# A change to a kernel

A Trainium2 kernel in raw Bass. Each change is traced through the code before it is run; then its result is given, and at the end why.

## The inputs

The reference program's inputs, by name, type and shape:

~~~text
x: float32 [12500, 64]
src: int32 [400000]
dst: int32 [400000]
edge_type_64: int32 [400000]
edge_weight1: float32 [400000, 1]
L0_gnn_W1: float32 [128, 64]
L0_gnn_b1: float32 [64]
L0_gnn_W2: float32 [64, 64]
L0_gnn_b2: float32 [64]
L0_gnn_Wg: float32 [64, 64]
L0_gnn_bg: float32 [64]
L1_gnn_W_attn: float32 [64, 128]
L1_gnn_b_attn: float32 [64]
L1_gnn_w_out: float32 [64]
L2_gnn_W1: float32 [64, 64]
L2_gnn_as1: float32 [64]
L2_gnn_ad1: float32 [64]
L2_gnn_b1: float32 [64]
L2_gnn_bn_gamma: float32 [64]
L2_gnn_bn_beta: float32 [64]
L2_gnn_bn_mean: float32 [64]
L2_gnn_bn_var: float32 [64]
L2_gnn_W2: float32 [64, 64]
L2_gnn_as2: float32 [64]
L2_gnn_ad2: float32 [64]
L2_gnn_b2: float32 [64]
L3_gnn_basis: float32 [64, 64, 64]
L3_gnn_comp: float32 [64, 64]
L3_gnn_bias: float32 [64]
L3_gnn_res_w: float32 [64, 64]
L3_gnn_res_b: float32 [64]
L3_gnn_gamma: float32 [64]
L3_gnn_beta: float32 [64]
~~~

## The kernel

This version passes the check below. Parts that the changes do not touch are left out, as marked.

~~~python
from contextlib import ExitStack, contextmanager
# ... lines 2 to 7 stand in the diff
AX = mybir.AxisListType.X
P = 128
N = 12500
E = 400000
D = 64
R = 64
K = -(-N // P)
NP = P * K
L = E // P
T = 25
CH = L // T
RING = 3
# ... lines 20 to 23 left out
NSMP = L // T
# ... lines 25 to 32 left out
HALF = PART // 2
# ... lines 34 to 37 left out
def chunk_loop(eng, body):
    for j in range(HEAD):
        body(j, j % RING, j // RING)
    with eng.Fori(0, OUTER) as i:
        for v in range(RING):
            j = HEAD + v
            body(i * RING + j, j % RING, i + j // RING)
# ... lines 45 to 51 stand in the diff
            self.base += self.k
        self.j, self.per, self.k = j, per, 0
    def end_chunk(self):
        assert self.k == self.per, (self.k, self.per)
    def end_loop(self, chunks):
        self.base, self.j, self.k = self.base + chunks * self.per, None, 0
    def __call__(self, ins):
        self.k += 1
# ... lines 60 to 65 stand in the diff
def bc(ap, axis, shape):
    return ap.unsqueeze(axis).to_broadcast(shape)
def program(nc, x, src, dst, ety, ew, W, out):
    dram = lambda name, shape, dt=F32: nc.dram_tensor(name, shape, dt, kind="Internal").ap()
# ... lines 70 to 72 left out
    idx3_d = dram("idx3_d", [P, L], I32)
# ... lines 74 to 76 left out
    firstad_d = dram("firstad_d", [E, 1])
# ... lines 78 to 81 left out
    wr_d = dram("wr_d", [R, D * D])
    y_d = dram("y_d", [NP * R, D])
# ... lines 84 to 89 left out
    with ctx:
        ctx.enter_context(nc.allow_non_contiguous_dma(reason="columns of one element per partition"))
        def sb(c, name, shape, dt=F32):
            return c.enter_context(nc.sbuf_tensor(name, shape, dt))
# ... lines 94 to 103 left out
        def sem(name):
            scopes[-1].append(nc.alloc_semaphore(name))
            return scopes[-1][-1]
        def pool_dma_sem(name):
            return ctx.enter_context(nc.semaphore(name))
        bank = [ctx.enter_context(nc.psum_tensor(f"bank{i}", [P, 512], F32)) for i in range(8)]
        x_sb = sb(ctx, "x_sb", [P, K, D])
        ident = sb(ctx, "ident", [P, P])
# ... lines 112 to 114 left out
        cont = sb(ctx, "cont", [P, L])
# ... lines 116 to 125 left out
        with phase() as c:
            dst_i = sb(c, "dst_i", [P, L], I32)
            dstf = sb(c, "dstf", [P, L])
            prev0_i = sb(c, "prev0_i", [P, 1], I32)
            prev0 = sb(c, "prev0", [P, 1])
            src_i = sb(c, "src_i", [P, L], I32)
            ety_i = sb(c, "ety_i", [P, L], I32)
            zeros = sb(c, "zeros", [P, 6435])
# ... lines 134 to 146 left out
            lastq = sb(c, "lastq", [P, 1])
            valid = sb(c, "valid", [P, 1])
            trash_i = sb(c, "trash_i", [P, 1], I32)
            s_x0, s_x, s_dst, s_src, s_zero, s_iota, s_mask = (sem(n) for n in (
# ... lines 151 to 159 stand in the diff
            def _(sp):
                sp.dma_start(dst_i[:, :], dst_c).then_inc(s_dst, 16)
                sp.wait_ge(s_iota, 1)
                sp.dma_start(prev0_i[1:P, :], dst_c[0:P - 1, L - 1:L]).then_inc(s_dst, 16)
# ... lines 164 to 167 left out
                sp.wait_ge(s_i3, 1)
                sp.dma_start(idx3_d[:, :], src_i[:, :]).then_inc(s_i3d, 16)
                sp.wait_ge(s_st, 1)
                sp.dma_start(start_d.rearrange("(p k) f -> p (k f)", k=K), start[:, :]).then_inc(s_std, 16)
                sp.wait_ge(s_std, 16)
                sp.dma_start(end[0:P - 1, K - 1:K], start_d.rearrange("(p k) f -> p (k f)", k=K)[1:P, 0:1])\
                    .then_inc(s_en, 16)
                sp.wait_ge(s_la, 1)
                sp.dma_start(nodes(last_d), last_i[:, :]).then_inc(s_lad, 16)
                sp.wait_ge(s_i3d, 16)
            @block.scalar
            def _(act):
                xv = x_sb[:, :, :].rearrange("p k f -> p (k f)")
# ... lines 181 to 184 left out
                act.dma_start(xv[126:127, :], rows(126, 127)).then_inc(s_x, 16)
                rest = N - 127 * K
                act.dma_start(xv[127:128, 0:rest * D],
                              x[127 * K:N, :].rearrange("(p k) f -> p (k f)", k=rest)).then_inc(s_x, 16)
# ... lines 189 to 198 stand in the diff
                step = Steps(pool, s_mask)
                pool.iota(nid_i[:, :], [[1, K]], base=0, channel_multiplier=K)
                pool.iota(hi_i[:, :], [[0, 1]], base=L, channel_multiplier=L)
                pool.iota(trash_i[:, :], [[0, 1]], base=NP, channel_multiplier=1)
                pool.memset(prev0_i[:, :], -1).then_inc(s_iota, 1)
                step(pool.memset(ident[:, :], 0.0))
# ... lines 205 to 207 left out
                step(pool.affine_select(out=ident[:, :], in_=ident[:, :], compare_op=ALU.not_equal, fill=1.0,
# ... lines 209 to 214 left out
                for a in range(ACCS):
                    pool.dma_start(acc_d[a].rearrange("(p q) f -> p (q f)", p=P), zeros[:, :])\
                        .then_inc(acc_landed[a], 16)
                pool.wait_ge(s_smpd, 16)
                pool.wait_ge(s_b1, 1)
                for k in range(K):
                    pool.indirect_dma_start(
                        out=big[:, k * NSMP:(k + 1) * NSMP], out_offset=None, in_=smp_d,
                        in_offset=bass.IndirectOffsetOnAxis(ap=blk_i[:, k:k + 1], axis=0)).then_inc(s_g1, 16)
                pool.wait_ge(s_b2, 1)
                runs = dst.rearrange("(a b) -> a b", b=T)
                bigi = big[:, :].bitcast(I32)
                for k in range(K):
                    pool.indirect_dma_start(
                        out=bigi[:, k * T:(k + 1) * T], out_offset=None, in_=runs,
                        in_offset=bass.IndirectOffsetOnAxis(ap=blk_i[:, k:k + 1], axis=0)).then_inc(s_g2, 16)
                pool.wait_ge(s_lad, 16)
                pool.indirect_dma_start(
                    out=lastq_i[:, :], out_offset=None, in_=last_d,
                    in_offset=bass.IndirectOffsetOnAxis(ap=dst_i[:, 0:1], axis=0)).then_inc(s_lq, 16)
# ... lines 235 to 237 left out
            def _(pe):
                pe.wait_ge(s_cast, 1)
                pe.wait_ge(s_mask, 7)
                pe.matmul(bank[0][:, 0:P], lhsT=dstf[:, 0:1].to_broadcast([P, P]), rhs=ident[:, :],
                          start=True, stop=True)
                pe.matmul(bank[1][:, 0:P], lhsT=dstf[:, L - 1:L].to_broadcast([P, P]), rhs=ident[:, :],
                          start=True, stop=True).then_inc(s_row, 1)
            @block.vector
            def _(dve):
                step = Steps(dve, sem("order_setup"))
                dve.memset(x_sb[:, :, :], 0.0).then_inc(s_x0, 1)
                dve.memset(zeros[:, :], 0.0).then_inc(s_zero, 1)
                dve.wait_ge(s_dst, 32)
                step(dve.tensor_copy(dstf[:, :], dst_i[:, :]))
                step(dve.tensor_copy(smp[:, :], dstf[:, 0:L:T]))
# ... lines 253 to 256 left out
                step(dve.tensor_tensor(cont[:, 1:L], dstf[:, 1:L], dstf[:, 0:L - 1], ALU.is_equal))
# ... lines 258 to 267 left out
                step(dve.tensor_scalar(blk[:, :], cnt[:, :], 1.0, 0.0, ALU.subtract, ALU.max))
                dve.tensor_copy(blk_i[:, :], blk[:, :]).then_inc(s_b1, 1)
# ... lines 270 to 273 left out
                step(dve.tensor_scalar(cnt[:, :], cnt[:, :], 1.0, 0.0, ALU.subtract, ALU.max))
                step(dve.scalar_tensor_tensor(blk[:, :], blk[:, :], float(NSMP), cnt[:, :], ALU.mult, ALU.add))
                dve.tensor_copy(blk_i[:, :], blk[:, :]).then_inc(s_b2, 1)
# ... lines 277 to 279 left out
                dve.scalar_tensor_tensor(src_i[:, :], src_i[:, :], float(R), ety_i[:, :], ALU.mult, ALU.add)\
                    .then_inc(s_i3, 1)
# ... lines 282 to 289 left out
                dve.tensor_copy(end[:, 0:K - 1], start[:, 1:K]).then_inc(s_st, 1)
                dve.wait_ge(s_en, 16)
                dve.wait_ge(s_st, 1)
                step(dve.tensor_tensor(nonempty[:, :], end[:, :], start[:, :], ALU.is_gt))
                step(dve.tensor_scalar(end[:, :], end[:, :], 1.0, 0.0, ALU.subtract, ALU.max))
                dve.tensor_copy(last_i[:, :], end[:, :]).then_inc(s_la, 1)
# ... lines 296 to 304 left out
        def projection(tag, c, h_in, w, bias, cols, tab, off):
            xT = [sb(c, f"{tag}_xT{b}", [D, 2, HALF // 2 * P]) for b in range(2)]
            s_t, s_cp, s_mm, s_o = (sem(f"{tag}_{n}") for n in ("turned", "turn_copied", "multiplied", "put"))
            per_bank = 512 // cols
            def turn(pe, g):
# ... lines 310 to 312 left out
                for u in range((k1 - k0) // 2):
                    last = pe.transpose(bank[g % 2][:, u * P:(u + 1) * P],
                                        h_in[:, k0 + 2 * u:k0 + 2 * u + 2, :].rearrange("p k f -> p (k f)"),
                                        ident[:, :])
                last.then_inc(s_t, 1)
            def copy(act, g):
                k0, k1 = HALVES[g]
                n = (k1 - k0) // 2 * P
                act.wait_ge(s_t, g + 1)
                if g >= 2:
                    act.wait_ge(s_mm, g - 1)
                act.activation(xT[g % 2][:, 0, 0:n], bank[g % 2][0:D, 0:n], ACT.Copy)
                act.activation(xT[g % 2][:, 1, 0:n], bank[g % 2][D:2 * D, 0:n], ACT.Copy).then_inc(s_cp, 1)
            def multiply(pe, g):
# ... lines 327 to 330 left out
                for k in range(k1 - k0):
                    o = bank[2 + 2 * (g % 2) + k // per_bank]
                    last = pe.matmul(o[:, k % per_bank * cols:(k % per_bank + 1) * cols],
                                     lhsT=xT[g % 2][:, k % 2, k // 2 * P:(k // 2 + 1) * P], rhs=w,
                                     start=True, stop=True)
                last.then_inc(s_mm, 1)
            def put(dve, step, g):
                k0, k1 = HALVES[g]
                dve.wait_ge(s_mm, g + 1)
                for n, k in enumerate(range(k0, k1, per_bank)):
# ... lines 341 to 344 left out
        def halves(q):
            return [g for g, (k, _) in enumerate(HALVES) if PARTS[q][0] <= k < PARTS[q][1]]
        def node_block(tag, collect=None, load=None, update=None, act_update=None, norm=False, proj=None):
            with phase() as c:
# ... lines 349 to 351 left out
                s_x, s_cen, s_sq, s_var, s_std, s_tab = (sem(f"{tag}_{n}") for n in (
# ... lines 353 to 358 left out
                def _(pool):
                    if collect is not None:
                        for q, (k0, k1) in enumerate(PARTS):
                            for k in range(k0, k1):
                                pool.indirect_dma_start(
                                    out=collect[:, k, :], out_offset=None, in_=state_d,
                                    in_offset=bass.IndirectOffsetOnAxis(ap=last_i[:, k:k + 1], axis=0))\
                                    .then_inc(s_all[q], 16)
                    if proj:
                        target, source = proj["scatter"]
                        for g, (k0, k1) in enumerate(HALVES):
                            pool.wait_ge(s_o, g + 1)
                            for k in range(k0, k1):
                                pool.indirect_dma_start(
                                    out=target, out_offset=bass.IndirectOffsetOnAxis(ap=first_i[:, k:k + 1], axis=0),
# ... lines 374 to 377 left out
                        pool.indirect_dma_start(
                            out=head[:, :], out_offset=None, in_=head_table,
                            in_offset=bass.IndirectOffsetOnAxis(ap=head_i[:, 0:1], axis=0)).then_inc(s_sc, 16)
# ... lines 381 to 402 left out
                def _(pe):
                    if proj:
                        for q in range(len(PARTS)):
                            pe.wait_ge(s_x, q + 1)
                            for g in halves(q):
                                turn(pe, g)
                            for g in halves(q):
                                multiply(pe, g)
                @block.scalar
                def _(act):
                    for q, (k0, k1) in enumerate(PARTS):
                        if act_update:
                            act_update(act, q, k0, k1)
                        if norm:
                            act.wait_ge(s_cen, q + 1)
                            act.activation(sq[:, 0:k1 - k0, :], x_sb[:, k0:k1, :], ACT.Square).then_inc(s_sq, 1)
                            act.wait_ge(s_var, q + 1)
                            act.activation(m[:, k0:k1], m[:, k0:k1], ACT.Sqrt).then_inc(s_std, 1)
                        if proj:
                            for g in halves(q):
                                copy(act, g)
                @block.vector
                def _(dve):
                    step = Steps(dve, sem(f"order_{tag}"))
# ... lines 427 to 433 left out
                    for q, (k0, k1) in enumerate(PARTS):
                        xq, mq = x_sb[:, k0:k1, :], m[:, k0:k1]
# ... lines 436 to 440 left out
                        if norm:
                            step(dve.tensor_reduce(mq, xq, AX, ALU.add))
                            step(dve.tensor_scalar(mq, mq, 1.0 / D, None, ALU.mult))
                            dve.tensor_tensor(xq, xq, bc(mq, 2, wide), ALU.subtract).then_inc(s_cen, 1)
# ... lines 445 to 449 left out
                            dve.wait_ge(s_std, q + 1)
# ... lines 451 to 456 left out
        def layernorm(dve, act, step, sq, m, s_var, s_std, part):
            if part == "act":
                act.wait_ge(s_var, 1)
                act.activation(m[:, :], m[:, :], ACT.Sqrt).then_inc(s_std, 1)
                return
            step(dve.tensor_reduce(m[:, :], x_sb[:, :, :], AX, ALU.add))
            step(dve.tensor_scalar(m[:, :], m[:, :], 1.0 / D, None, ALU.mult))
            step(dve.tensor_tensor(x_sb[:, :, :], x_sb[:, :, :], bc(m[:, :], 2, [P, K, D]), ALU.subtract))
            step(dve.tensor_tensor(sq, x_sb[:, :, :], x_sb[:, :, :], ALU.mult))
            step(dve.tensor_reduce(m[:, :], sq, AX, ALU.add))
            dve.tensor_scalar(m[:, :], m[:, :], 1.0 / D, LN_EPS, ALU.mult, ALU.add).then_inc(s_var, 1)
            dve.wait_ge(s_std, 1)
            step(dve.reciprocal(m[:, :], m[:, :]))
            step(dve.tensor_tensor(x_sb[:, :, :], x_sb[:, :, :], bc(m[:, :], 2, [P, K, D]), ALU.mult))
# ... lines 471 to 475 left out
        with phase() as c:
# ... lines 477 to 480 left out
            s_w, s_bz, s_t, s_tc, s_g = (sem(f"l0w_{n}") for n in ("loaded", "cleared", "turned", "copied", "product"))
            block = c.enter_context(nc.Block())
            @block.sync
            def _(sp):
                sp.dma_start(w_pair[:, 0:D], W["L0_gnn_W1"][0:D, :]).then_inc(s_w, 16)
                sp.dma_start(w_pair[:, D:2 * D], W["L0_gnn_W1"][D:2 * D, :]).then_inc(s_w, 16)
                sp.dma_start(w_ig[:, 0:D], W["L0_gnn_W2"]).then_inc(s_w, 16)
                sp.dma_start(wg[:, :], W["L0_gnn_Wg"]).then_inc(s_w, 16)
                sp.dma_start(b2c[:, :], W["L0_gnn_b2"].unsqueeze(1)).then_inc(s_w, 16)
                sp.dma_start(b2r[:, 0:D], W["L0_gnn_b2"].unsqueeze(0)).then_inc(s_w, 16)
                sp.dma_start(b2r[:, D:2 * D], W["L0_gnn_bg"].unsqueeze(0)).then_inc(s_w, 16)
                sp.dma_start(bias_pair[:, D:2 * D], bc(W["L0_gnn_b1"], 0, [P, D])).then_inc(s_w, 16)
            @block.tensor
            def _(pe):
                pe.wait_ge(s_w, 128)
                pe.transpose(bank[0][0:D, 0:D], w_ig[:, 0:D], ident[0:D, 0:D]).then_inc(s_t, 1)
                pe.matmul(bank[1][0:1, 0:D], lhsT=b2c[:, :], rhs=wg[:, :], start=True, stop=True).then_inc(s_t, 1)
                pe.wait_ge(s_tc, 1)
                pe.matmul(bank[2][0:D, 0:D], lhsT=w2T[:, :], rhs=wg[:, :], start=True, stop=True).then_inc(s_g, 1)
            @block.vector
            def _(dve):
                step = Steps(dve, sem("order_l0w"))
                step(dve.memset(bias_pair[:, 0:D], 0.0))
                dve.wait_ge(s_w, 128)
                dve.wait_ge(s_t, 2)
                dve.tensor_copy(w2T[:, :], bank[0][0:D, 0:D]).then_inc(s_tc, 1)
                step(dve.tensor_tensor(b2r[:, D:2 * D], b2r[:, D:2 * D], bank[1][0:1, 0:D], ALU.add))
                for g in range(GRP):
                    dve.tensor_copy(bias_ig[:, g, :], b2r[:, :])
                dve.wait_ge(s_g, 1)
                step(dve.tensor_copy(w_ig[:, D:2 * D], bank[2][0:D, 0:D]))
        head0 = sb(w0, "head0", [P, D])
        with phase() as c:
            tab = sb(c, "tab0", [P, K, 2 * D])
            node_block("pair", proj={
                "of": (x_sb, w_pair[:, 0:2 * D], bias_pair[:, :], 2 * D, tab, 0),
                "stores": [(tabB_d, D, 2 * D), (tabA_d, 0, D)],
                "scatter": (firstrows_d, lambda k: tab[:, k, D:2 * D]), "head": (head0, tabB_d)})
        with phase() as c:
# ... lines 520 to 534 left out
            earlier = sb(c, "earlier", [P, GRP, P])
# ... lines 536 to 548 left out
            def _(sp):
                def body(j, r, n):
                    sp.wait_ge(s_to, j + 1)
                    sp.dma_start(idx[r][:, :], src_c[:, bass.ds(j * T, T)]).then_inc(s_idx[r], 16)
                    sp.wait_ge(s_brf, j + 1)
                    sp.dma_start(Br[r][:, :, :].rearrange("p t f -> p (t f)"),
                                 first_v[:, bass.ds(j * (T * D), T * D)]).then_inc(s_br[r], 16)
                chunk_loop(sp, body)
            @block.gpsimd
            def _(pool):
                def gather(j, r, n, t):
                    pool.indirect_dma_start(
                        out=G[r][:, t, :], out_offset=None, in_=tabA_d,
                        in_offset=bass.IndirectOffsetOnAxis(ap=idx[r][:, t:t + 1], axis=0)).then_inc(s_g[r], 16)
# ... lines 563 to 587 left out
            def _(act):
# ... lines 589 to 595 left out
                def body(j, r, n):
                    act.wait_ge(s_br[r], n * 16 + 16)
                    hold(act, s_F, j + 1)
                    act.activation(BT[:, :, :].rearrange("p f t -> p t f"), Br[r][:, :, :], ACT.Copy).then_inc(s_brf, 1)
                    act.activation(keep[:, :, 1:T],
                                   bc(cont[:, bass.ds(j * T + 1, T - 1)], 1, [P, D, T - 1]), ACT.Copy).then_inc(s_bt, 1)
                    relu(j, 0)
                    for g, (t0, m) in enumerate(GROUPS):
# ... lines 604 to 613 left out
                        act.activation(sums[r][:, t0:t0 + m, :], psC, ACT.Copy).then_inc(s_Co, 1)
# ... lines 615 to 649 left out
            def _(dve):
                step = Steps(dve, sem("order_e0"))
# ... lines 652 to 703 left out
                def _(sp):
                    xv = x_sb[:, :, :].rearrange("p k f -> p (k f)")
                    rows = lambda a, b: out[a * K:b * K, :].rearrange("(p k) f -> p (k f)", k=K)
                    for a, b in ((0, 96), (96, 126), (126, 127)):
                        sp.dma_start(rows(a, b), xv[a:b, :]).then_inc(s_out, 16)
                    rest = N - 127 * K
                    sp.dma_start(out[127 * K:N, :].rearrange("(p k) f -> p (k f)", k=rest),
                                 xv[127:128, 0:rest * D]).then_inc(s_out, 16)
                    sp.wait_ge(s_out, 64)
        def segments(tag, kind, table, idx_src, head, wrow, fin):
            width = {"attn": ROW + D, "gat": ROW, "rel": D}[kind]
            chans = D if kind == "rel" else D + 1
            with phase() as c:
# ... lines 717 to 740 left out
                s_st = [sem(f"{tag}_rows_stored{r}") for r in range(RING)]
# ... lines 742 to 752 left out
                def _(sp):
                    if kind == "gat":
                        sp.dma_start(adst[:, :], firstad_d.rearrange("(p l) f -> p (l f)", p=P)).then_inc(s_ad, 16)
                    def body(j, r, n):
                        if since(j, RING):
                            sp.wait_ge(s_used, j - (RING - 1))
                        sp.dma_start(idx[r][:, :], idx_src[:, bass.ds(j * T, T)]).then_inc(s_idx[r], 16)
                        if kind == "rel":
                            sp.dma_start(norm[r][:, :], norm_v[:, bass.ds(j * T, T)]).then_inc(s_br[r], 16)
                        if kind == "attn":
                            if since(j, RING):
                                sp.wait_ge(s_turn, j - (RING - 1))
                            sp.dma_start(Br[r][:, :, :].rearrange("p t f -> p (t f)"),
                                         first_v[:, bass.ds(j * (T * D), T * D)]).then_inc(s_br[r], 16)
                    chunk_loop(sp, body)
                @block.gpsimd
                def _(pool):
                    def body(j, r, n):
                        hold(pool, s_idx[r], n * 16 + 16)
                        if since(j, RING):
                            hold(pool, s_used, j - (RING - 1))
                        for t in range(T):
                            pool.indirect_dma_start(
                                out=G[r][:, t, :], out_offset=None, in_=table,
                                in_offset=bass.IndirectOffsetOnAxis(ap=idx[r][:, t:t + 1], axis=0))\
                                .then_inc(s_g[r], 16)
                    chunk_loop(pool, body)
                @block.scalar
                def _(act):
                    act.wait_ge(s_ini, 1)
                    def body(j, r, n):
                        if kind == "attn":
# ... lines 785 to 787 left out
                            act.activation(BT[:, :, :].rearrange("p f t -> p t f"), Br[r][:, :, :], ACT.Copy)
                            act.activation(keep[:, :, 1:T],
                                           bc(cont[:, bass.ds(j * T + 1, T - 1)], 1, [P, D, T - 1]),
                                           ACT.Copy).then_inc(s_turn, 1)
# ... lines 792 to 797 left out
                        act.activation(decay[:, :, 1:T],
                                       bc(wd[:, 0, 1:T], 1, [P, chans, T - 1]), ACT.Copy).then_inc(s_dc, 1)
                        if since(j, RING):
                            act.wait_ge(s_st[r], n * 16)
                        act.wait_ge(s_O, j + 1)
                        act.activation(rows[r][:, :, 0:chans].rearrange("p t f -> p f t"), O[:, :, :], ACT.Copy)\
                            .then_inc(s_rows, 1)
                        if kind != "rel":
                            act.activation(rows[r][:, :, D + 1], top[:, 1:T + 1], ACT.Copy).then_inc(s_rows, 1)
                        act.wait_ge(s_rows, (j + 1) * (1 if kind == "rel" else 2))
                        act.dma_start(state_v[:, bass.ds(j * (T * ROW), T * ROW)],
                                      rows[r][:, :, :].rearrange("p t f -> p (t f)")).then_inc(s_st[r], 16)
                    chunk_loop(act, body)
                    for r in range(RING):
                        act.wait_ge(s_st[r], 16 * len(range(r, CH, RING)))
                @block.vector
                def _(dve):
                    step = Steps(dve, sem(f"order_{tag}"))
# ... lines 816 to 830 left out
                    def body(j, r, n):
                        step.chunk(j, {"attn": 11, "gat": 10, "rel": 3}[kind])
                        step(dve.tensor_scalar(contc[:, :], cont[:, bass.ds(j * T, T)], 1.0, None, ALU.mult))
# ... lines 834 to 847 left out
                        if kind == "gat":
                            step(dve.tensor_tensor(logit[:, :], adst[:, bass.ds(j * T, T)], G[r][:, :, D + 1],
# ... lines 850 to 856 left out
                        else:
                            if since(j, 1):
                                dve.wait_ge(s_rows, j * 2)
                            step(dve.tensor_scalar(reset[:, :], contc[:, :], 1.0, BIG, ALU.subtract, ALU.mult))
# ... lines 861 to 864 left out
                            step(dve.tensor_tensor(arg[:, 0, :], arg[:, 0, :], top[:, 1:T + 1], ALU.subtract))
                            dve.tensor_tensor(arg[:, 1, :], logit[:, :], top[:, 1:T + 1], ALU.subtract)\
# ... lines 867 to 889 left out
        def hand_on(tag, fin):
            with phase() as c:
# ... lines 892 to 897 left out
                s_row, s_d, s_ex, s_m, s_t, s_c, s_in, s_ab, s_eab, s_new = (
# ... lines 899 to 904 left out
                def _(pe):
                    pe.matmul(bank[0][:, 0:P], lhsT=fin[:, D + 1:ROW].to_broadcast([P, P]), rhs=ident[:, :],
                              start=True, stop=True).then_inc(s_row, 1)
                    pe.wait_ge(s_m, 1)
                    pe.transpose(bank[1][:, 0:P], ex[:, :], ident[:, :]).then_inc(s_t, 1)
                    pe.wait_ge(s_c, 1)
                    pe.matmul(bank[2][:, 0:D + 1], lhsT=exT[:, :], rhs=fin[:, 0:D + 1],
                              start=True, stop=True).then_inc(s_in, 1)
                @block.scalar
                def _(act):
                    act.wait_ge(s_d, 1)
                    act.activation(ex[:, :], t1[:, :], ACT.Exp).then_inc(s_ex, 1)
                    act.wait_ge(s_ab, 1)
                    act.activation(ab[:, :], ab[:, :], ACT.Exp).then_inc(s_eab, 1)
                @block.gpsimd
                def _(pool):
                    pool.indirect_dma_start(out=U[:, :], out_offset=None, in_=state_d,
                                            in_offset=bass.IndirectOffsetOnAxis(ap=lastq_i[:, 0:1], axis=0))\
                        .then_inc(s_u, 16)
                    pool.wait_ge(s_new, 1)
                    pool.indirect_dma_start(out=state_d,
                                            out_offset=bass.IndirectOffsetOnAxis(ap=fix_i[:, 0:1], axis=0),
                                            in_=U[:, :], in_offset=None,
                                            bounds_check=E - 1, oob_is_err=False).then_inc(s_fix, 16)
                    pool.wait_ge(s_fix, 16)
                @block.vector
                def _(dve):
                    step = Steps(dve, sem(f"order_{tag}"))
                    step(dve.tensor_scalar(t1[:, :], carryT[:, :], 1.0, BIG, ALU.subtract, ALU.mult))
# ... lines 934 to 936 left out
                    dve.tensor_scalar(t1[:, :], t1[:, :], tops[:, 0:1], None, ALU.subtract).then_inc(s_d, 1)
                    dve.wait_ge(s_ex, 1)
                    dve.tensor_tensor(ex[:, :], ex[:, :], carryT[:, :], ALU.mult).then_inc(s_m, 1)
                    dve.wait_ge(s_t, 1)
# ... lines 941 to 943 left out
                    step(dve.tensor_tensor(ab[:, 0:1], tops[:, 0:1], tops[:, 1:2], ALU.subtract))
                    dve.tensor_tensor(ab[:, 1:2], U[:, D + 1:ROW], tops[:, 1:2], ALU.subtract).then_inc(s_ab, 1)
# ... lines 946 to 951 left out
        with phase() as w:
# ... lines 953 to 958 left out
            with phase() as c:
                s_w, s_t = sem("l1w_loaded"), sem("l1w_turned")
                block = c.enter_context(nc.Block())
                @block.sync
                def _(sp):
                    sp.dma_start(w_raw[:, :], W["L1_gnn_W_attn"]).then_inc(s_w, 16)
                    sp.dma_start(bias1[:, D:2 * D], bc(W["L1_gnn_b_attn"], 0, [P, D])).then_inc(s_w, 16)
                    sp.dma_start(wout[:, :], bc(W["L1_gnn_w_out"], 0, [P, D])).then_inc(s_w, 16)
                @block.tensor
                def _(pe):
                    pe.wait_ge(s_w, 48)
                    pe.transpose(bank[0][0:D, 0:D], w_raw[:, 0:D], ident[0:D, 0:D])
                    pe.transpose(bank[0][0:D, D:2 * D], w_raw[:, D:2 * D], ident[0:D, 0:D]).then_inc(s_t, 1)
                @block.vector
                def _(dve):
                    dve.memset(bias1[:, 0:D], 0.0)
                    dve.wait_ge(s_t, 1)
                    dve.tensor_copy(w_attn[:, :], bank[0][0:D, 0:2 * D])
            with phase() as c:
# ... lines 978 to 987 left out
                def update(dve, step, q, k0, k1):
# ... lines 989 to 996 left out
                    step(dve.tensor_tensor(x_sb[:, k0:k1, :], x_sb[:, k0:k1, :], B[:, 0, 0:n, 0:D], ALU.add))
                def extra(dve, step, k0, k1):
                    step(dve.memset(tab[:, k0:k1, D:ROW], 1.0))
                    step(dve.tensor_copy(tab[:, k0:k1, 0:D], x_sb[:, k0:k1, :]))
                node_block("n0", load=load, update=update, norm=True, proj={
                    "of": (x_sb, w_attn[:, :], bias1[:, :], 2 * D, tab, ROW), "extra": extra,
# ... lines 1003 to 1006 left out
        with phase() as w:
# ... lines 1008 to 1016 left out
            with phase() as c:
# ... lines 1018 to 1021 left out
                def _(sp):
                    for i in range(2):
                        sp.dma_start(w2c[i][:, :], W[f"L2_gnn_W{i + 1}"]).then_inc(s_w, 16)
                    for n, t in rowsw.items():
                        sp.dma_start(t[:, :], bc(W[f"L2_gnn_{n}"], 0, [P, D])).then_inc(s_w, 16)
                @block.scalar
                def _(act):
                    act.wait_ge(s_v, 1)
                    act.activation(rowsw["bn_var"][:, :], rowsw["bn_var"][:, :], ACT.Sqrt).then_inc(s_s, 1)
                @block.vector
                def _(dve):
                    step = Steps(dve, sem("order_l2w"))
                    g, be, mu, va = (rowsw[f"bn_{n}"][:, :] for n in ("gamma", "beta", "mean", "var"))
                    dve.memset(zero_row[:, :], 0.0)
                    dve.wait_ge(s_w, 16 * 12)
                    dve.tensor_scalar(va, va, BN_EPS, None, ALU.add).then_inc(s_v, 1)
                    dve.wait_ge(s_s, 1)
                    step(dve.reciprocal(va, va))
                    step(dve.tensor_tensor(g, g, va, ALU.mult))
                    step(dve.tensor_tensor(mu, mu, g, ALU.mult))
                    step(dve.tensor_tensor(be, be, mu, ALU.subtract))
            def conv_tables(conv, h_in):
# ... lines 1044 to 1051 left out
                return {"of": (h_in, w2c[conv - 1][:, :], zero_row[:, :], D, tab, 0), "extra": extra,
                        "stores": [(tabS_d, None, ad), (tabH_d, 0, ROW)],
                        "scatter": (firstad_d, lambda k: ad[:, k:k + 1]), "head": (heads[conv - 1], tabS_d)}
            with phase() as c:
# ... lines 1056 to 1058 left out
                def update(dve, step, q, k0, k1):
# ... lines 1060 to 1066 left out
                    step(dve.tensor_tensor(x_sb[:, k0:k1, :], x_sb[:, k0:k1, :], z[:, 0:n, :], ALU.add))
                node_block("n1", collect=S, update=update, norm=True, proj=conv_tables(1, x_sb))
            for conv in (1, 2):
# ... lines 1070 to 1073 left out
                with phase() as c:
# ... lines 1075 to 1085 left out
                    def update(dve, step, q, k0, k1):
# ... lines 1087 to 1092 left out
                        step(dve.tensor_scalar(mm, ne, 1.0, BIG, ALU.subtract, ALU.mult))
# ... lines 1094 to 1096 left out
                        step(dve.tensor_tensor(a, o, t, ALU.subtract))
                        dve.tensor_tensor(b, mm, t, ALU.subtract).then_inc(s_ab, 1)
# ... lines 1099 to 1113 left out
                            step(dve.tensor_tensor(hq, hq, bc(rowsw["bn_beta"][:, :], 1, wide), ALU.add))
                        else:
                            xq = x_sb[:, k0:k1, :]
                            step(dve.scalar_tensor_tensor(xq, zz, 0.0, xq, ALU.max, ALU.add))
# ... lines 1118 to 1124 stand in the diff
            NB = R * D // 512
            with phase() as c:
                comp = sb(c, "comp", [R, R])
                compT = sb(c, "compT", [R, R])
# ... lines 1129 to 1134 stand in the diff
                @block.sync
                def _(sp):
                    sp.dma_start(comp[:, :], W["L3_gnn_comp"]).then_inc(s_w, 16)
                    sp.dma_start(basis[:, :], W["L3_gnn_basis"].rearrange("b i o -> b (i o)")).then_inc(s_w, 16)
                    sp.dma_start(res_raw[:, :], W["L3_gnn_res_w"]).then_inc(s_w, 16)
                    for n, t in rows3.items():
                        sp.dma_start(t[:, :], bc(W[f"L3_gnn_{n}"], 0, [P, D])).then_inc(s_w, 16)
                    sp.wait_ge(s_w, 16 * 7)
# ... lines 1143 to 1151 stand in the diff
                    pe.transpose(bank[0][0:R, 0:R], comp[:, :], ident[0:R, 0:R])
                    pe.transpose(bank[0][0:D, D:2 * D], res_raw[:, :], ident[0:D, 0:D]).then_inc(s_t, 1)
                    pe.wait_ge(s_tc, 2)
                    for q in range(NB):
                        pe.matmul(bank[q][0:R, :], lhsT=compT[:, :], rhs=basis[:, q * 512:(q + 1) * 512],
                                  start=True, stop=True).then_inc(s_mm, 1)
                @block.vector
                def _(dve):
                    dve.wait_ge(s_t, 1)
                    dve.tensor_copy(compT[:, :], bank[0][0:R, 0:R]).then_inc(s_tc, 1)
                    dve.tensor_copy(w_res[:, :], bank[0][0:D, D:2 * D]).then_inc(s_tc, 1)
# ... lines 1163 to 1177 stand in the diff
                def trips(eng, body):
                    for t in range(3):
                        body(t, t % 2, t // 2)
                    with eng.Fori(0, (TRIPS - 5) // 2) as i:
                        body(i * 2 + 3, 1, i + 1)
                        body(i * 2 + 4, 0, i + 2)
                    for t in range(TRIPS - 2, TRIPS):
# ... lines 1185 to 1200 stand in the diff
                        for m in range(2 * NB):
                            h, q, e = m // NB, m % NB, m % 2
                            if m == 4 and not (isinstance(t, int) and t == TRIPS - 1):
# ... lines 1204 to 1212 stand in the diff
                    for m in range(e, 2 * NB, 2):
                        h, q = m // NB, m % NB
                        if q == e and since(t, 2):
                            hold(eng, s_y[2 * b + h], n * 16)
                        eng.wait_ge(s_mm[e], t * NB + (m // 2 + 1))
                        copy(yb[2 * b + h][:, q * 512:(q + 1) * 512], bank[1 + m % 4][:, :]).then_inc(s_ev[e], 1)
                        if m // 2 == 3 and not (isinstance(t, int) and t == TRIPS - 1):
                            turned(t + 1, 1 - b)
                @block.scalar
# ... lines 1222 to 1228 stand in the diff
                @block.vector
# ... lines 1230 to 1236 stand in the diff
                def _(sp):
                    def body(t, b, n):
                        for h in range(2):
                            for e in range(2):
                                sp.wait_ge(s_ev[e], t * NB + NB // 2 * (h + 1))
                            sp.dma_start(y_v[:, bass.ds(t * (2 * R * D) + h * R * D, R * D)], yb[2 * b + h][:, :])\
                                .then_inc(s_y[2 * b + h], 16)
                    trips(sp, body)
                    for b in range(4):
                        sp.wait_ge(s_y[b], 16 * len(range(b // 2, TRIPS, 2)))
            segments("e3", "rel", y_d, idx3_d, None, None, fin3)
            hand_on("f3", fin3)
            with phase() as c:
# ... lines 1250 to 1256 left out
                turn, copy, multiply, put, s_o = projection("l3p", c, x_sb, w_res[:, :], rows3["res_b"][:, :], D, res, 0)
                s_var, s_std, s_p, s_tot, s_bv, s_bs = (sem(f"n3_{n}") for n in (
# ... lines 1259 to 1261 left out
                def _(pool):
                    for k in range(K):
                        pool.indirect_dma_start(out=S[:, k, :], out_offset=None, in_=state_d,
                                                in_offset=bass.IndirectOffsetOnAxis(ap=last_i[:, k:k + 1], axis=0))\
                            .then_inc(s_all, 16)
                    pool.wait_ge(s_all, 16 * K)
                @block.tensor
                def _(pe):
                    turn(pe, 0)
                    for g in range(len(HALVES)):
                        if g + 1 < len(HALVES):
                            turn(pe, g + 1)
                        multiply(pe, g)
                    for v in range(2):
                        pe.wait_ge(s_p, v + 1)
                        pe.matmul(bank[v][:, 0:D], lhsT=ones[:, :], rhs=part[:, :], start=True, stop=True)\
                            .then_inc(s_tot, 1)
                @block.scalar
                def _(act):
                    for g in range(len(HALVES)):
                        copy(act, g)
                    act.wait_ge(s_bv, 1)
                    act.activation(mean[:, :], mean[:, :], ACT.Sqrt).then_inc(s_bs, 1)
                    layernorm(None, act, None, None, m, s_var, s_std, "act")
                @block.vector
                def _(dve):
                    step = Steps(dve, sem("order_n3"))
# ... lines 1289 to 1302 left out
                    step(dve.tensor_tensor(y, y, bc(mean[:, :], 1, [P, K, D]), ALU.subtract))
# ... lines 1304 to 1313 left out
                    step(dve.tensor_tensor(x_sb[:, :, :], x_sb[:, :, :], y, ALU.add))
                    layernorm(dve, None, step, y, m, s_var, s_std, "dve")
# ... lines 1316 to 1338 left out
~~~

## The check

Each version is built for the chip and then run in the instruction-level simulator with its race detector on. The run must end, and the outputs must be finite and agree with the reference within bounds. A version can fail by a data race, a semaphore race, a deadlock, NaN or inf, wrong values, a read of memory that it has not written, or a refusal by the build. The simulator fills memory that was never written with NaN and refuses most reads of bytes that still belong to an earlier tile.

## Change 1, to the kernel above

~~~diff
--- before.py
+++ after.py
@@ -2,6 +2,7 @@
 import concourse.bass as bass
 from concourse import mybir
 F32 = mybir.dt.float32
+BF16 = mybir.dt.bfloat16
 I32 = mybir.dt.int32
 ALU = mybir.AluOpType
 ACT = mybir.ActivationFunctionType
@@ -45,7 +46,8 @@
 def since(j, first):
     return not isinstance(j, int) or j >= first
 class Steps:
-    def __init__(self, eng, sem):
+    def __init__(self, eng, sem, apart=False):
+        self.apart = apart
         self.eng, self.sem, self.base, self.j, self.per, self.k = eng, sem, 0, None, 0, 0
     def chunk(self, j, per):
         if self.j is None:
@@ -60,6 +62,8 @@
         ins.then_inc(self.sem, 1)
         value = self.base + self.k if self.j is None else self.j * self.per + (self.base + self.k)
         self.eng.wait_ge(self.sem, value)
+        if self.apart:
+            self.eng.nop(nofuse=True)
 def hold(eng, sem, value):
     eng.wait_ge(sem, value)
     eng.nop(nofuse=True)
@@ -151,9 +155,10 @@
                 "x_cleared", "x_loaded", "dst_loaded", "src_loaded", "zeros_set", "iota_done", "mask_done"))
             s_cast, s_row, s_rowc, s_smp, s_smpd = (sem(n) for n in (
                 "dst_cast", "row_spread", "row_copied", "samples_cut", "samples_stored"))
-            s_b1, s_b2, s_st, s_std, s_en, s_la, s_lad, s_i3, s_i3d, s_fill = (sem(n) for n in (
+            s_b1, s_b2, s_st, s_std, s_en, s_la, s_lad, s_i3, s_i3d = (sem(n) for n in (
                 "block_found", "run_found", "start_found", "start_stored", "end_loaded", "last_found",
-                "last_stored", "idx3_made", "idx3_stored", "firstrows_cleared"))
+                "last_stored", "idx3_made", "idx3_stored"))
+            s_fill = [sem(f"firstrows_cleared{b}") for b in range(2)]
             s_g1, s_g2, s_lq = (pool_dma_sem(n) for n in ("samples_gathered", "runs_gathered", "lastq_gathered"))
             block = c.enter_context(nc.Block())
             @block.sync
@@ -189,10 +194,12 @@
                 act.wait_ge(s_zero, 1)
                 fr = firstrows_d.rearrange("(p l) f -> p (l f)", p=P)
                 for b in range(32):
-                    act.dma_start(fr[:, b * 6250:(b + 1) * 6250], zeros[:, 0:6250]).then_inc(s_fill, 16)
-                    act.wait_ge(s_fill, (b + 1) * 16)
-                act.dma_start(firstad_d.rearrange("(p l) f -> p (l f)", p=P), zeros[:, 0:L]).then_inc(s_fill, 16)
-                act.wait_ge(s_fill, 33 * 16)
+                    act.dma_start(fr[:, b * 6250:(b + 1) * 6250], zeros[:, 0:6250]).then_inc(s_fill[b % 2], 16)
+                    if b >= 1:
+                        act.wait_ge(s_fill[(b - 1) % 2], ((b - 1) // 2 + 1) * 16)
+                act.wait_ge(s_fill[1], 16 * 16)
+                act.dma_start(firstad_d.rearrange("(p l) f -> p (l f)", p=P), zeros[:, 0:L]).then_inc(s_fill[0], 16)
+                act.wait_ge(s_fill[0], 17 * 16)
                 act.wait_ge(s_x, 64)
             @block.gpsimd
             def _(pool):
@@ -1118,7 +1125,10 @@
                     node_block(f"{tg}n", collect=S, update=update, act_update=act_update, norm=(conv == 2),
                                proj=conv_tables(2, h_mid) if conv == 1 else None)
         with phase() as w:
-            w3 = sb(w, "w3", [D, R * D])
+            w_hh = sb(w, "w_hh", [P, R * D], BF16)
+            w_mm = sb(w, "w_mm", [P, R * D], BF16)
+            w_lh = sb(w, "w_lh", [P, R * D], BF16)
+            identb = sb(w, "identb", [P, P], BF16)
             w_res = sb(w, "w_res", [D, D])
             rows3 = {n: sb(w, f"row_{n}", [P, D]) for n in ("bias", "res_b", "gamma", "beta")}
             fin3 = sb(w, "fin3", [P, ROW])
@@ -1129,6 +1139,8 @@
                 basis = sb(c, "basis", [R, D * D])
                 wr = sb(c, "wr", [R, D * D])
                 res_raw = sb(c, "res_raw", [D, D])
+                w3 = sb(c, "w3", [P, R * D])
+                s_hi = sem("l3w_high_made")
                 s_w, s_t, s_tc, s_mm, s_wr, s_wrd, s_w3 = (sem(f"l3w_{n}") for n in (
                     "loaded", "turned", "copied", "mixed", "mix_copied", "mix_stored", "mix_loaded"))
                 block = c.enter_context(nc.Block())
@@ -1143,9 +1155,15 @@
                     sp.wait_ge(s_wr, NB)
                     sp.dma_start(wr_d, wr[:, :]).then_inc(s_wrd, 16)
                     sp.wait_ge(s_wrd, 16)
-                    sp.dma_start(w3[:, :].rearrange("i (r o) -> i r o", o=D),
+                    sp.dma_start(w3[0:D, :].rearrange("i (r o) -> i r o", o=D),
                                  wr_d.rearrange("r (i o) -> i r o", o=D)).then_inc(s_w3, 16)
-                    sp.wait_ge(s_w3, 16)
+                @block.scalar
+                def _(act):
+                    act.wait_ge(s_wrd, 16)
+                    act.dma_start(w3[D:P, :].rearrange("i (r o) -> i r o", o=D),
+                                  wr_d.rearrange("r (i o) -> i r o", o=D)).then_inc(s_w3, 16)
+                    act.wait_ge(s_hi, 1)
+                    act.activation(w_lh[D:P, :], w_hh[D:P, :], ACT.Copy)
                 @block.tensor
                 def _(pe):
                     pe.wait_ge(s_w, 16 * 7)
@@ -1163,15 +1181,24 @@
                     for q in range(NB):
                         dve.wait_ge(s_mm, q + 1)
                         dve.tensor_copy(wr[:, q * 512:(q + 1) * 512], bank[q][0:R, :]).then_inc(s_wr, 1)
+                    step = Steps(dve, s_hi)
+                    dve.tensor_copy(identb[:, :], ident[:, :])
+                    dve.wait_ge(s_w3, 32)
+                    step(dve.tensor_copy(w_hh[:, :], w3[:, :]))
+                    step(dve.tensor_tensor(w3[:, :], w3[:, :], w_hh[:, :], ALU.subtract))
+                    step(dve.tensor_copy(w_mm[:, :], w3[:, :]))
+                    step(dve.tensor_tensor(w3[0:D, :], w3[0:D, :], w_mm[0:D, :], ALU.subtract))
+                    step(dve.tensor_copy(w_lh[0:D, :], w3[0:D, :]))
             with phase() as c:
-                xc = sb(c, "l3_xc", [P, 2 * D])
-                xT = [sb(c, f"l3_xT{b}", [D, 2 * P]) for b in range(2)]
+                xc = sb(c, "l3_xc", [P, 2, 4, D], BF16)
+                left = sb(c, "l3_left", [P, 2, D])
+                xT = [sb(c, f"l3_xT{b}", [P, 4 * P], BF16) for b in range(2)]
+                turned_x = bank[0][:, 0:2 * P].bitcast(BF16)
                 yb = [sb(c, f"yb{b}", [P, R * D]) for b in range(4)]
                 s_cut, s_t, s_lo, s_hi = (sem(f"l3t_{n}") for n in ("cut", "turned", "low_copied", "high_copied"))
                 s_mm = [sem(f"l3t_multiplied{e}") for e in range(2)]
                 s_ev = [sem(f"l3t_copied{e}") for e in range(2)]
                 s_y = [sem(f"l3t_stored{b}") for b in range(4)]
-                xf = x_sb[:, :, :].rearrange("p k f -> p (k f)")
                 y_v = y_d.rearrange("(p q) f -> p (q f)", p=P)
                 TRIPS = K // 2
                 block = c.enter_context(nc.Block())
@@ -1185,16 +1212,29 @@
                         body(t, t % 2, t // 2)
                 @block.gpsimd
                 def _(pool):
+                    step = Steps(pool, sem("order_l3t"), apart=True)
                     def body(t, b, n):
                         if since(t, 1):
                             hold(pool, s_t, t)
-                        pool.tensor_copy(xc[:, :], xf[:, bass.ds(t * (2 * D), 2 * D)]).then_inc(s_cut, 1)
+                        high, middle, high2, low = (xc[:, :, i, :] for i in range(4))
+                        all_left = left[:, :, :]
+                        step.chunk(t, 5)
+                        step(pool.tensor_copy(all_left, x_sb[:, bass.ds(t * 2, 2), :]))
+                        step(pool.tensor_copy(high, all_left))
+                        step(pool.tensor_tensor(all_left, all_left, high, ALU.subtract))
+                        pool.tensor_copy(high2, high)
+                        step(pool.tensor_copy(middle, all_left))
+                        step(pool.tensor_tensor(all_left, all_left, middle, ALU.subtract))
+                        pool.tensor_copy(low, all_left).then_inc(s_cut, 1)
                     trips(pool, body)
                 @block.tensor
                 def _(pe):
                     def turn(t):
                         hold(pe, s_cut, t + 1)
-                        pe.transpose(bank[0][:, 0:P], xc[:, :], ident[:, :]).then_inc(s_t, 1)
+                        for i in range(4):
+                            ins = pe.transpose(turned_x[:, i * P:(i + 1) * P],
+                                               xc[:, i // 2, 2 * (i % 2):2 * (i % 2) + 2, :], identb[:, :])
+                        ins.then_inc(s_t, 1)
                     def body(t, b, n):
                         hold(pe, s_lo, t + 1)
                         hold(pe, s_hi, t + 1)
@@ -1204,9 +1244,11 @@
                                 turn(t + 1)
                             if m >= 4 or since(t, 1):
                                 hold(pe, s_ev[e], t * NB + (m // 2 - 1))
-                            pe.matmul(bank[1 + m % 4][:, :],
-                                      lhsT=xT[b][:, h * P:(h + 1) * P],
-                                      rhs=w3[:, q * 512:(q + 1) * 512], start=True, stop=True).then_inc(s_mm[e], 1)
+                            for i, (xpart, wpart) in enumerate(((0, w_hh), (0, w_mm), (1, w_lh))):
+                                ins = pe.matmul(bank[1 + m % 4][:, :],
+                                                lhsT=xT[b][:, (2 * h + xpart) * P:(2 * h + xpart + 1) * P],
+                                                rhs=wpart[:, q * 512:(q + 1) * 512], start=(i == 0), stop=(i == 2))
+                            ins.then_inc(s_mm[e], 1)
                     turn(0)
                     trips(pe, body)
                 def copies(eng, e, t, b, n, turned, copy):
@@ -1222,7 +1264,7 @@
                 def _(act):
                     def turned(t, b):
                         act.wait_ge(s_t, t + 1)
-                        act.activation(xT[b][:, 0:P], bank[0][0:D, 0:P], ACT.Copy).then_inc(s_lo, 1)
+                        act.activation(xT[b][:, 0:2 * P], turned_x[:, 0:2 * P], ACT.Copy).then_inc(s_lo, 1)
                     turned(0, 0)
                     trips(act, lambda t, b, n: copies(act, 0, t, b, n, turned,
                                                    lambda o, a: act.activation(o, a, ACT.Copy)))
@@ -1230,7 +1272,7 @@
                 def _(dve):
                     def turned(t, b):
                         dve.wait_ge(s_t, t + 1)
-                        dve.tensor_copy(xT[b][:, P:2 * P], bank[0][D:2 * D, 0:P]).then_inc(s_hi, 1)
+                        dve.tensor_copy(xT[b][:, 2 * P:4 * P], turned_x[:, 2 * P:4 * P]).then_inc(s_hi, 1)
                     turned(0, 0)
                     trips(dve, lambda t, b, n: copies(dve, 1, t, b, n, turned, lambda o, a: dve.tensor_copy(o, a)))
                 @block.sync
~~~

### Trace

1. Hunks in order.
- `BF16` is named.
- `Steps` gains `apart`, a `nop` after each wait.
- `s_fill` becomes two semaphores; the ACT fill of `firstrows_d` and `firstad_d` alternates between them.
- `w3` [64, 4096] is replaced by bf16 `w_hh`, `w_mm`, `w_lh` [128, 4096] and `identb`.
- `w3` returns as [128, 4096] fp32, with a new `s_hi`.
- SP loads `w3[0:D]` and drops its `s_w3` wait; a new ACT block loads `w3[D:P]` and copies `w_hh[D:P]` to `w_lh[D:P]`.
- DVE splits `w3` through `Steps(dve, s_hi)`.
- New `xc` [128,2,4,64] bf16, `left`, `xT` [128,512] bf16, and `turned_x`, a bf16 view of `bank[0][:, 0:256]`.
- Pool splits x; PE does four transposes and three matmuls per bank.
- ACT and DVE now copy column halves of `turned_x`, each over all 128 partitions.

2. Fill semaphores. Can two DMAs in flight share a semaphore? b=0 goes on `s_fill[0]`. b=1 goes on `s_fill[1]`, then waits `s_fill[0]` ≥ 16. b=2 goes on `s_fill[0]` after that wait, then waits `s_fill[1]` ≥ 16. b=31 goes on `s_fill[1]`, then waits `s_fill[0]` ≥ (30//2+1)·16 = 256, all 16 even fills. Next comes `s_fill[1]` ≥ 256. The `firstad_d` fill is the 17th on `s_fill[0]`, waited at 272. Every wait is met with one DMA outstanding on its semaphore, and 32·6250 = 200000 = 3125·64 columns are disjoint.

3. Loading `w3`. Both halves read `wr_d` after `s_wrd` ≥ 16, on SP and on ACT. Both increment `s_w3`; the only wait is `dve.wait_ge(s_w3, 32)`, the full count. The removed `sp.wait_ge(s_w3, 16)` is replaced by that DVE wait, which precedes every read of `w3`.

4. Weight split. `s_hi` counts 1 to 5 over the five steps. ACT waits `s_hi` ≥ 1, which only the `w_hh` copy can give first. ACT reads `w_hh[D:P]`; step 2 on DVE also only reads it. ACT writes `w_lh[D:P]`, DVE writes `w_lh[0:D]`: disjoint partitions, together the whole tensor. The two-input ops start both operands at partition 0. The `identb` copy has no semaphore; its first read, like that of `w_lh[D:P]`, lies in the next phase, as with the unsignalled `dve.tensor_copy(w_attn...)` earlier. The body of `phase()` is left out.

5. Pool split. `step.chunk(t, 5)` against the body: `left` copy, `high`, subtract, `middle`, subtract make five. TRIPS = 98//2 = 49; t = 0,1,2 static, the loop has 22 trips for t = 3..46, then 47, 48. Part of `chunk` is left out of the print; the wait value `j * per + base + k` gives 5t+1..5t+5.
- `pool.tensor_copy(high2, high)` has no semaphore. It reads `high` after the wait on step 2.
- The next overwrite of `high` is step 2 of trip t+1, behind `hold(pool, s_t, t+1)`, which follows `s_cut` from the later `low` copy.
- `low` reads `left`; step 1 of trip t+1 overwrites it after the same hold, so the chain `s_cut`, PE, `s_t` orders them.
- `high2` is covered by the increment on the later `low` copy. All operands span the same 128 partitions, so each Q7 core handles its own rows in order; the Trainium skill's warning about cores concerns partitions written by a different core, which does not arise here.
- All operands are SBUF, legal for GpSimd.

6. Transposes and arithmetic. i = 0..3 takes node i//2, parts (high, middle) or (high2, low), 128 columns each, into 128 bf16 columns of `turned_x`. Output dtype equals input dtype, runs are even and word aligned, 1 KiB in all within bank 0. For node h, `xpart` 0 is [xh; xm] and `xpart` 1 is [xh; xl]. The three matmuls give (xh+xm)·wh, (xh+xm)·wm, and xh·wl + xl·wh, since `w_lh` is [wl; wh]. The dropped terms are about 2^-24 relative. `start=(i == 0)` opens one group per bank 1..4, and the transposes clear bits of bank 0 only. Shapes are K=128, M=128, N=512. The sum matches the fp32 product.

7. Reuse of bank 0 and `xT`. `turn(t+1)` runs at m == 4 after `hold(pe, s_lo, t + 1)` and `hold(pe, s_hi, t + 1)`, so both copies of trip t have finished. `turned(t + 1, 1 - b)` writes `xT[1-b]` after `s_t` ≥ t+2, which comes from the last transpose, issued after all matmuls of trip t−1; matmuls complete in program order. `s_mm[e]` still rises once per m, on the last matmul. These counts hold.

8. The two readers of bank 0. Before the change ACT read `bank[0][0:D, 0:P]` and DVE read `bank[0][D:2 * D, 0:P]`: quadrants 0–1 against quadrants 2–3. Now ACT reads `turned_x[:, 0:2 * P]`, bytes 0–511, and DVE reads `turned_x[:, 2 * P:4 * P]`, bytes 512–1023, both on partitions 0–127 of bank 0. Is there an order between them?
- ACT: `act.wait_ge(s_t, t + 1)`, copy, increments `s_lo`.
- DVE: `dve.wait_ge(s_t, t + 1)`, copy, increments `s_hi`.
- Only PE waits on `s_lo` and `s_hi`; neither engine waits on the other.
- At `turned(0, 0)` both are the first instructions of their engines and are released by the same increment, `s_t` = 1.
- - In later trips ACT copies after m = 6, DVE after m = 7, again with neither copy waiting for the other.

The Trainium skill, PSUM — Partial Sum Buffer, states that two engines on one bank and quadrant at once raise a collision, ScalarE read against VectorE read included, even at disjoint columns, while different quadrants of a bank run clean. The old split by partition was the clean case; the new split by column puts both engines on all four quadrants with nothing ordering them. This is a PSUM bank conflict, present from t = 0.

9. Space. In the trips phase per partition: three weights 24 KiB (was 16), `yb` 64 KiB, `xT` 2 KiB, `xc` 1 KiB, `left` and `identb` under 1 KiB. In the weight phase `w3`, `basis`, `wr` take 48 KiB beside the 24. With `x_sb` 24.5 KiB and `cont` 12.2 KiB the printed part is far below the limit. The weights also stay live through `segments("e3", ...)`, 8 KiB more; its buffers are left out, so that total cannot be formed.

10. Weighing. The fill, the weight split, the Pool split and the matmul counts close. Possible earlier faults are a builder refusal of a bf16 operand form, which no printed line shows, and the unsignalled `high2` copy, which comes slightly earlier but is covered by the increment on the later `low` copy. The unordered ACT and DVE reads of bank 0 stand on every schedule from the first trip. The forecast is a data race in the form of a PSUM bank conflict.

Verdict before the run: it fails with a data race (chance of passing: 22 in 100).

### Result

The version failed with a data race.

~~~text
PsumBankConflict: PSUM bank conflict (core 0): Activation READ(bank0) and the earlier DVE READ(bank0) both use PSUM bank 0, partitions 0-31, and nothing orders them: the earlier instruction is DVE instruction #10513 and engine Activation is only synchronized with DVE instructions through #10512.
Prior Instruction I-16268 : DVE TensorCopy wait:S[l3t_turned]>=1 out=[dt.bfloat16@l3_xT0_set+256:[[512, 128], [1, 256]]] in=[dt.bfloat16@bank0_set+256:[[1024, 128], [1, 256]]]  update:S[l3t_high_copied]++1
Current Instruction I-16059 : ACT Activation wait:S[l3t_turned]>=1 out=[dt.bfloat16@l3_xT0_set:[[512, 128], [1, 256]]] in=[dt.bfloat16@bank0_set:[[1024, 128], [1, 256]], 0, 1, 0] func=ActivationFunctionType.Copy  update:S[l3t_low_copied]++1
~~~

## Trying a fix

Step 8 found this: ACT I-16059 (columns 0–255) and DVE I-16268 (`bank0_set+256`), both behind `l3t_turned` ≥ 1. A repair can give the readers different banks, disjoint quadrants or an order. Splitting by partition, as before the change, does it in two lines, without another bank or wait.

~~~diff
--- before.py
+++ after.py
@@ -1265,5 +1265,5 @@
                     def turned(t, b):
                         act.wait_ge(s_t, t + 1)
-                        act.activation(xT[b][:, 0:2 * P], turned_x[:, 0:2 * P], ACT.Copy).then_inc(s_lo, 1)
+                        act.activation(xT[b][0:D, :], turned_x[0:D, :], ACT.Copy).then_inc(s_lo, 1)
                     turned(0, 0)
                     trips(act, lambda t, b, n: copies(act, 0, t, b, n, turned,
@@ -1273,5 +1273,5 @@
                     def turned(t, b):
                         dve.wait_ge(s_t, t + 1)
-                        dve.tensor_copy(xT[b][:, 2 * P:4 * P], turned_x[:, 2 * P:4 * P]).then_inc(s_hi, 1)
+                        dve.tensor_copy(xT[b][D:P, :], turned_x[D:P, :]).then_inc(s_hi, 1)
                     turned(0, 0)
                     trips(dve, lambda t, b, n: copies(dve, 1, t, b, n, turned, lambda o, a: dve.tensor_copy(o, a)))
~~~

ACT now reads bank 0 on partitions 0–63 and DVE on 64–127, so they share no quadrant. Together they fill all 512 columns of `xT`, and PE waits for both `s_lo` and `s_hi` before any matmul; no count or space total moves. The remaining risk is a fault the stop at trip 0 hid, such as the unsignalled `high2` copy on reuse or the accuracy of the three products. Both close on the printed lines, so a pass is expected. Chance of passing: 84 in 100.

The patched version passed the check.

The run confirms the cure in the simulator; the patched version was not run on a chip. The readers of bank 0 now sit in different quadrants and so need no order between them. Given up is only the column split of these two copies: each engine takes 512 columns on 64 partitions instead of 256 on 128. A DVE wait on `s_lo` would also order them, at the cost of their overlap.

## Why change 1 failed

The rule comes from the Trainium skill, PSUM — Partial Sum Buffer: two engines on one bank and quadrant at once collide, reads against reads included, even at disjoint columns. The passing kernel had the same waits; only its split by partition kept the engines in different quadrants. By that page a run on a chip could go wrong too wherever the two reads overlap in time, with status 1004 and wrong data in colliding reads; not run on a chip.

The trace in hindsight. Step 8 decided it. One remark is false: step 5 says that part of `chunk` is left out of the print, but the second hunk of the diff and the kernel's print together give all of it, and it yields the wait values that the step states. Step 4 rested on the left-out body of `phase()`, and step 9 could not form the total for `segments("e3", ...)`. The version was built, so the feared refusal of a bf16 operand or of space did not occur. The patched version keeps the unsignalled `high2` copy and `identb` copy, so the checker accepts both; that settles nothing about the chip. Its agreement with the reference supports the arithmetic of step 6.

To carry over. When a change re-splits a PSUM tile between two engines, whether they read or write it, check whether both can now touch the same bank and quadrant with nothing that orders them; disjoint columns do not keep them apart, different banks or quadrants do.
